# A change to a kernel

A Trainium2 kernel in raw Bass. Each change is traced through the code before it is run; then its result is given, and at the end why.

## The inputs

From the reference program:

~~~python
kernel_name = 'mk_gnn_ffn_d1_gnn_r8_7c9049'
~~~

The reference program's inputs, by name, type and shape:

~~~text
x: float32 [1250, 512]
src: int32 [20000]
dst: int32 [20000]
L0_gnn_W_self: float32 [512, 512]
L0_gnn_W_neigh: float32 [512, 512]
L0_gnn_bias: float32 [512]
L0_gnn_gamma: float32 [512]
L0_gnn_beta: float32 [512]
L0_ffn_router_w: float32 [64, 512]
L0_ffn_bias: float32 [64]
L0_ffn_shared_w_gate: float32 [2, 256, 512]
L0_ffn_shared_w_up: float32 [2, 256, 512]
L0_ffn_shared_w_down: float32 [2, 512, 256]
L0_ffn_w_gate: float32 [64, 256, 512]
L0_ffn_w_up: float32 [64, 256, 512]
L0_ffn_w_down: float32 [64, 512, 256]
~~~

## The kernel

This version passes the check below. Parts that the changes do not touch are left out, as marked.

~~~python
from contextlib import ExitStack
# ... lines 2 to 7 stand in the diff
U32 = mybir.dt.uint32
ALU = mybir.AluOpType
ACT = mybir.ActivationFunctionType
AX = mybir.AxisListType
P = 128
N, D, E, F = 1250, 512, 64, 256
TOPK = 6
SH = 2
CAP = N * TOPK * 2 // E
NT = -(-N // P)
NPAD = NT * P
LAST = N - (NT - 1) * P
DC, FC = D // P, F // P
EPS = 1e-5
EDGES, EP = 20000, 125
ET = EDGES // EP
EH = ET // 2
G = 8
NG = ET // G
DEG = NPAD - 1
# ... lines 28 to 37 stand in the diff
    def mark(self, ins):
        ins.then_inc(self.sem, 1)
        self.n += 1
    def wait(self):
        self.eng.wait_ge(self.sem, self.n)
# ... lines 43 to 47 left out
def gnn_moe(nc, x, src, dst, w_self, w_neigh, bias, gamma, beta, router_w, router_b,
            shared_gu, shared_down, expert_w, out):
    ctx = ExitStack()
    with ctx:
        def sb(name, shape, dt):
# ... lines 53 to 74 stand in the diff
        gamma_b = sb("gamma_b", [P, D], F32)
        beta_b = sb("beta_b", [P, D], F32)
        xn = sb("xn", [P, NT, D], F32)
# ... lines 78 to 82 left out
        wint = sb("wint", [1, 2, NG], I32)
# ... lines 84 to 91 stand in the diff
        counts = sb("counts", [P, NT, CW], F32)
# ... lines 93 to 98 left out
        xw = sb("xw", [P, D], F32)
# ... lines 100 to 104 left out
        def place_over(words):
            taken[0] += words
            assert taken[0] <= G * NPAD
# ... lines 108 to 114 stand in the diff
        tw_t = place_over(D).rearrange("p (c m) -> p c m", c=DC)
        ct = place_over(NT * P).rearrange("p (q m) -> p q m", q=NT)
        cw = place_over(NPAD)
        st1 = sb("st1", [P, 16], F32)
        st2 = sb("st2", [P, 16], F32)
        t_t = sb("t_t", [P, NT, D], F32)
        logits = sb("logits", [P, NT, E], F32)
# ... lines 122 to 125 left out
        v8 = sb("v8", [P, NT, 8], F32)
        lgw = sb("lgw", [P, E], F32)
# ... lines 128 to 133 stand in the diff
        mask = sb("mask", [P, E], BF16)
        msum = sb("msum", [P, E], BF16)
        slot = sb("slot", [P, TOPK], F32)
        keep = sb("keep", [P, TOPK], F32)
# ... lines 138 to 150 stand in the diff
        tokidx = sb("tokidx", [P, 2 * E], I32)
        cnt = sb("cnt", [1, E], F32)
        rank_f = sb("rank_f", [1, U + E], F32)
        rank = sb("rank", [1, U + E], I32)
# ... lines 155 to 170 stand in the diff
        s_cst = sem("consts_set")
# ... lines 172 to 175 left out
        s_past = {n: sem(f"past_{n}") for n in ("dve", "pe", "sp", "pool", "act")}
# ... lines 177 to 191 left out
        s_t, s_tst = sem("t_ready"), sem("t_stored")
        s_tT, s_tTc, s_lg, s_lgc = sem("t_T"), sem("t_T_copied"), sem("logits_done"), sem("logits_copied")
        s_tk = sem("t_T_kept")
        s_tt2 = sem("t_T_staged")
# ... lines 196 to 225 stand in the diff
            sp.dma_start(dst_i[:, :, :], dst.rearrange("(h t p) -> t h p", h=2, p=EP)).then_inc(s_dst, 16)
            sp.dma_start(src_i[:, :, :], src.rearrange("(h t p) -> t h p", h=2, p=EP)).then_inc(s_src, 16)
            sp.dma_start(xs[:, 0:NT - 1, :], x[0:(NT - 1) * P, :].rearrange("(t p) d -> p t d", p=P)).then_inc(s_x, 16)
            sp.wait_ge(s_xpad, 1)
            sp.dma_start(xs[0:LAST, NT - 1, :], x[(NT - 1) * P:N, :]).then_inc(s_x, 16)
            sp.dma_start(ws[:, :, :], w_self).then_inc(s_w, 16)
            sp.dma_start(wn[:, :, :], w_neigh).then_inc(s_wn, 16)
            sp.dma_start(rw[:, :, :], router_w).then_inc(s_rw, 16)
            for buf, vec in ((bias_b, bias), (gamma_b, gamma), (beta_b, beta), (rb, router_b)):
# ... lines 235 to 282 stand in the diff
            g.memset(xs[96:P, NT - 1, :], 0.0).then_inc(s_xpad, 1)
            pool.wait_ge(s_xpad, 1)
            g.memset(ident[:, :], 0.0).then_inc(s_idt, 1)
            g.memset(before[:, :], 1.0).then_inc(s_idt, 1)
# ... lines 287 to 291 left out
            g.iota(iota_h[:, :], [[1, CW]], base=0, channel_multiplier=0,
                   allow_small_or_imprecise_dtypes=True).then_inc(s_cst, 1)
# ... lines 294 to 296 left out
            for b in range(2):
                g.memset(hot_src[b][:, :, DEG:NPAD], 1.0).then_inc(s_hot0, 1)
            g.memset(counts[:, :, :], 0.0).then_inc(s_cc, 1)
            g.iota(iota_e[:, :], [[1, E]], base=0, channel_multiplier=0,
# ... lines 301 to 306 stand in the diff
            g.memset(zrow1[:, :], 0.0).then_inc(s_cst, 1)
            g.memset(rank_f[:, :], 0.0).then_inc(s_cst, 1)
            g.memset(zrows[:, :], 0.0).then_inc(s_z, 1)
            pool.wait_ge(s_xn, 1)
            g.tensor_copy(xw[:, :], xn[:, 0, :]).then_inc(s_xw, 1)
            with pool.Fori(1, NT) as w:
                pool.wait_ge(s_xT, w)
                g.tensor_copy(xw[:, :], xn[:, bass.ds(w, 1), :].rearrange("p a n -> p (a n)")).then_inc(s_xw, 1)
            with pool.Fori(0, NT) as w:
                pool.wait_ge(s_tTc, w + 1)
# ... lines 317 to 322 stand in the diff
                g.tensor_copy(idxb[h][s][:, :], tokidx[:, bass.ds(2 * e + h, 1)]).then_inc(e_idx, 1)
                pool.wait_ge(e_idx, 1)
# ... lines 325 to 357 stand in the diff
            pe.wait_ge(s_cst, 1)
# ... lines 359 to 478 left out
            def up_(w, par):
                if not isinstance(w, int) or w:
                    pe.wait_ge(s_hm, w)
# ... lines 482 to 488 stand in the diff
                gate_(w, par)
                if not first:
# ... lines 491 to 502 left out
            T.matmul(ps[:, 5, 0:P], zero_h[:, :], zero_h[:, :], start=False, stop=True,
                     skip_group_check=True).then_inc(s_tab, 1)
            pe.wait_ge(s_mask, NT + 1)
            T.matmul(ps[0:1, 6, 0:E], ones[:, 0:1], msum[:, :], start=True, stop=True).then_inc(s_cnt, 1)
            hidden_T(NT - 1)
            down(NT - 1)
# ... lines 509 to 548 stand in the diff
                r = [None, None] + r
                if first:
# ... lines 551 to 577 stand in the diff
            expert_body(E // U - 1, last=True)
        @block.scalar
        def _(act):
            A = nc.scalar
            def later(w):
                return not isinstance(w, int) or w > 0
            def flat(a):
                return a.rearrange("p a n -> p (a n)")
# ... lines 586 to 625 left out
            with act.Fori(1, NP) as k:
                roots(2 * k - 2)
                roots(2 * k - 1)
                neigh(k, 0)
# ... lines 630 to 635 stand in the diff
                    act.wait_ge(s_up, w - 1)
                A.activation(flat(tt2[par][:, :, :]), flat(t_t[:, bass.ds(w, 1), :]), ACT.Copy).then_inc(s_tt2, 1)
# ... lines 638 to 656 left out
            with act.Fori(1, NT // 2) as i:
                for par in range(2):
                    stage(2 * i + par, par)
# ... lines 660 to 704 stand in the diff
        def _(dve):
            V = nc.vector
            own = Steps(dve, dv)
            def later(w):
                return not isinstance(w, int) or w > 0
            def flat(a):
                return a.rearrange("p a n -> p (a n)")
# ... lines 712 to 730 left out
            own.mark(V.tensor_single_scalar(wint[:, 0, :], wint[:, 0, :], 7, ALU.arith_shift_right))
# ... lines 732 to 738 stand in the diff
            own.wait()
# ... lines 740 to 835 left out
            def tile(w):
# ... lines 837 to 853 left out
                V.tensor_scalar(tw[:, :], xrow, st2[:, 6:7], st2[:, 10:11], ALU.subtract, ALU.mult).then_inc(s_t, 1)
            def router(w):
                dve.wait_ge(s_tT, w + 1)
                if later(w):
# ... lines 858 to 884 stand in the diff
                own.wait()
                if later(w):
# ... lines 887 to 891 left out
            def place(w):
                ok = valid[:, bass.ds(w, 1)]
# ... lines 894 to 902 left out
                own.mark(V.scalar_tensor_tensor(out=lo[:, :], in0=half[:, :], scalar=float(-P), in1=slot[:, :],
                                                op0=ALU.mult, op1=ALU.add))
# ... lines 905 to 925 stand in the diff
# ... lines 926 to 928 left out
            def hidden(w):
# ... lines 930 to 933 left out
                V.tensor_tensor(hsh[:, :], ps[:, 1, :], sg[:, :], ALU.mult).then_inc(s_hm, 1)
            def base_row(w):
                xrow = flat(xs[:, bass.ds(w, 1), :])
# ... lines 937 to 942 stand in the diff
            own.restart()
            with dve.Fori(1, NT) as w:
# ... lines 945 to 950 left out
            own.mark(V.tensor_tensor(msum[:, :], msum[:, :], mask[:, :], ALU.add))
# ... lines 952 to 1038 stand in the diff
    import numpy as np
    import concourse.bacc as bacc
    from concourse.bass_utils import run_bass_kernel_spmd
    def chunks(a):
# ... lines 1043 to 1045 left out
    def rows(a):
        a = np.asarray(a)
        return a.reshape(-1, a.shape[-1]).T
    gu = np.concatenate([np.asarray(L0_ffn_w_gate), np.asarray(L0_ffn_w_up)], axis=1)
    gu = gu.transpose(0, 2, 1).reshape(E, DC, P, 2 * F).transpose(0, 2, 1, 3).reshape(E, P, DC * 2 * F)
    dn = np.asarray(L0_ffn_w_down).transpose(0, 2, 1).reshape(E, FC, P, D).transpose(0, 2, 1, 3).reshape(E, P, FC * D)
    sdn = np.asarray(L0_ffn_shared_w_down).transpose(0, 2, 1).reshape(SH * F, D)
    arrays = {
        "x": x, "src": src, "dst": dst,
        "w_self": chunks(t(L0_gnn_W_self)), "w_neigh": chunks(t(L0_gnn_W_neigh)),
        "bias": L0_gnn_bias, "gamma": L0_gnn_gamma, "beta": L0_gnn_beta,
        "router_w": chunks(t(L0_ffn_router_w)), "router_b": L0_ffn_bias,
        "shared_gu": chunks(np.concatenate([rows(L0_ffn_shared_w_gate), rows(L0_ffn_shared_w_up)], axis=1)),
# ... lines 1059 to 1063 left out
    for name in arrays:
        arrays[name] = np.ascontiguousarray(arrays[name])
        a = arrays[name]
# ... lines 1067 to 1070 stand in the diff
~~~

## The check

Each version is built for the chip and then run in the instruction-level simulator with its race detector on. The run must end, and the outputs must be finite and agree with the reference within bounds. A version can fail by a data race, a semaphore race, a deadlock, NaN or inf, wrong values, a read of memory that it has not written, or a refusal by the build. The simulator fills memory that was never written with NaN and refuses most reads of bytes that still belong to an earlier tile. The race detector takes semaphore waits and drains, with what follows from them, as order. Queue order serves between TensorE's matmuls and transposes, except in the row-tile case below; on another engine it does not order a compute instruction's write after an earlier compute instruction's read, whatever the distance. It also counts as data races, when nothing orders them, two engines on one PSUM bank and 32-partition quadrant, reads included; two matmuls from different row tiles of one tiling mode into one bank and quadrant; and two Pool instructions in which different Q7 cores both read or both write the same 16 partitions, the cores being counted from each operand's start partition. A wait on an engine's compute instruction covers its earlier compute instructions. Most reads of SBUF or PSUM bytes last written under another tensor's name are refused, padding included.

## Change 1, to the kernel above

~~~diff
--- before.py
+++ after.py
@@ -2,6 +2,7 @@
 import concourse.bass as bass
 from concourse import mybir
 F32 = mybir.dt.float32
+F32R = mybir.dt.float32r
 BF16 = mybir.dt.bfloat16
 F16 = mybir.dt.float16
 I32 = mybir.dt.int32
@@ -28,10 +29,12 @@
 CW = -(-(N + P) // 4) * 4
 NP = NT // 2
 assert NG == 2 * NT
-SLOTS = 2 * P
-ZROW = E * SLOTS
+TW = D + E
+ROWS = N + P
 U = 4
-WCOL = DC * 2 * F + FC * D
+WG = DC * 2 * F
+WCOL = WG + FC * D
+EARLY_REST = (G * NPAD + 2 * DC * D + NT * D) - (4 * WCOL + 8 * DC * P + 4 * FC * P + 4 * F)
 class Steps:
     def __init__(self, eng, sem):
         self.eng, self.sem, self.n = eng, sem, 0
@@ -53,22 +56,35 @@
             return ctx.enter_context(nc.sbuf_tensor(name, shape, dt))
         def sem(name):
             return ctx.enter_context(nc.semaphore(name))
-        t_dram = nc.dram_tensor("t_rows", [NPAD, D], F32).ap()
-        y_dram = nc.dram_tensor("y_rows", [ZROW + P, D], F32).ap()
+        t_dram = nc.dram_tensor("t_rows", [ROWS, TW], F32).ap()
         ps = ctx.enter_context(nc.psum_tensor("ps", [P, 8, 512], F32))
         acc = [ps[:, 3 * b:3 * b + 3, :].rearrange("p b n -> p (b n)") for b in range(2)]
+        with ExitStack() as early:
+            def sb_early(name, shape, dt):
+                return early.enter_context(nc.sbuf_tensor(name, shape, dt))
+            hot_all = sb_early("hot_all", [P, 2, G, NPAD], BF16)
+            ws = sb_early("ws", [P, DC, D], F32)
+            wn = sb_early("wn", [P, DC, D], F32)
+            xs = sb_early("xs", [P, NT, D], F32)
+        hot_src = [hot_all[0:EP, b, :, :] for b in range(2)]
+        w_hi = [sb(f"w_hi{b}", [P, WCOL], F32R) for b in range(2)]
+        w_lo = [sb(f"w_lo{b}", [P, WCOL], F32R) for b in range(2)]
+        xt = [[[sb(f"xt_{part}{h}_{b}", [P, DC, P], F32R) for b in range(2)] for h in range(2)] for part in ("hi", "lo")]
+        ht = [[sb(f"ht_{part}{h}", [P, FC, P], F32R) for h in range(2)] for part in ("hi", "lo")]
+        sil = [sb(f"sil{h}", [P, F], F32) for h in range(2)]
+        hh = [sb(f"hh{h}", [P, F], F32) for h in range(2)]
+        sb("early_rest", [P, EARLY_REST], F32)
         iota_h = sb("iota_h", [P, CW], F16)
         iota_e = sb("iota_e", [P, E], F32)
         ident = sb("ident", [P, P], F32)
         before = sb("before", [P, P], BF16)
         ones = sb("ones", [P, P], BF16)
         zero_h = sb("zero_h", [P, P], F16)
-        zrows = sb("zrows", [P, D], F32)
+        zrows = sb("zrows", [P, TW], F32)
         tok_f = sb("tok_f", [P, NT], F32)
+        tok1_f = sb("tok1_f", [P, NT], F32)
+        dump_f = sb("dump_f", [P, 1], F32)
         valid = sb("valid", [P, NT], F32)
-        xs = sb("xs", [P, NT, D], F32)
-        ws = sb("ws", [P, DC, D], F32)
-        wn = sb("wn", [P, DC, D], F32)
         rw = sb("rw", [P, DC, E], F32)
         rb = sb("rb", [P, E], F32)
         bias_b = sb("bias_b", [P, D], F32)
@@ -84,8 +100,6 @@
         wtab_f = sb("wtab_f", [1, 3, NG], F32)
         zrow1 = sb("zrow1", [1, E], F32)
         wtab = sb("wtab", [1, 3, NG], I32)
-        hot_all = sb("hot_all", [P, 2, G, NPAD], BF16)
-        hot_src = [hot_all[0:EP, b, :, :] for b in range(2)]
         hot_dst = [sb(f"hot_dst{b}", [EP, G, P], BF16) for b in range(2)]
         hot_more = sb("hot_more", [EP, G, P], BF16)
         dist = sb("dist", [EP, G, P], BF16)
@@ -108,7 +122,7 @@
             return over[:, taken[0] - words:taken[0]]
         wsg = place_over(DC * 2 * D).rearrange("p (c n) -> p c n", c=DC)
         nsum_t = place_over(DC * 2 * P).rearrange("p (c m) -> p c m", c=DC)
-        hn = place_over(D)
+        empty = place_over(2 * E)
         h0 = place_over(D)
         h1 = place_over(D)
         tw = place_over(D)
@@ -128,6 +142,7 @@
         v8w = sb("v8w", [P, 8], F32)
         i8 = sb("i8", [P, 8], U32)
         i6 = sb("i6", [P, TOPK], F32)
+        i6_all = sb("i6_all", [P, NT, TOPK], F32)
         ctf = ct[:, :, :].rearrange("p a n -> p (a n)")
         hot_e = ctf[:, 0:TOPK * E].rearrange("p (k e) -> p k e", k=TOPK)
         hot_s = ctf[:, TOPK * E:2 * TOPK * E].rearrange("p (k e) -> p k e", k=TOPK)
@@ -138,13 +153,11 @@
         half = sb("half", [P, TOPK], F32)
         lo = sb("lo", [P, TOPK], F32)
         hi = sb("hi", [P, TOPK], F32)
-        yrow = sb("yrow", [P, TOPK], F32)
-        yidx = sb("yidx", [P, NT, TOPK], I32)
         vm1 = sb("vm1", [P, NT], F32)
         ex6 = sb("ex6", [P, NT, TOPK], F32)
         zsum = sb("zsum", [P, 2, NT], F32)
         rden = sb("rden", [P, NT], F32)
-        gate = sb("gate", [P, NT, TOPK], F32)
+        gates = sb("gates", [P, NT, E], F32)
         hot_w = TOPK * P // 2
         hot_lo, hot_hi = (cw[:, q * hot_w:(q + 1) * hot_w].bitcast(F16).rearrange("p (k m) -> p k m", k=TOPK)
                           for q in range(2))
@@ -155,16 +168,9 @@
         cflat = counts[:, :, :].rearrange("p w n -> p (w n)")
         wbuf = [cflat[:, s * WCOL:(s + 1) * WCOL] for s in range(U)]
         idxb = [[sb(f"idx{h}_{s}", [P, 1], I32) for s in range(U)] for h in range(2)]
-        gx = [[xn[:, U * h + s, :] for s in range(U)] for h in range(2)]
-        xt = [ct[:, DC * h:DC * h + DC, :] for h in range(2)]
-        sil = [cw[:, F * h:F * h + F] for h in range(2)]
-        ht = [cw[:, F * (2 + h):F * (3 + h)].rearrange("p (c m) -> p c m", c=FC) for h in range(2)]
-        hh = [xw[:, F * h:F * h + F] for h in range(2)]
-        yb = [[t_t[:, U * h + s, :] for s in range(U)] for h in range(2)]
-        yg = [[xn[:, k, :] for k in range(TOPK)], None]
-        yg[1] = [t_t[:, k, :] for k in range(TOPK)]
-        cidx = [[sb(f"cidx{b}_{k}", [P, 1], I32) for k in range(TOPK)] for b in range(2)]
-        oacc = [tw, hn]
+        xflat = xn[:, :, :].rearrange("p w n -> p (w n)")
+        gx = [[xflat[:, (U * h + s) * TW:(U * h + s + 1) * TW] for s in range(U)] for h in range(2)]
+        yb = [[t_t[:, 2 * h + b, :] for b in range(2)] for h in range(2)]
         s_src, s_dst, s_x, s_w, s_wn, s_vec, s_rw = (sem(n) for n in (
             "src_in", "dst_in", "x_in", "w_self_in", "w_neigh_in", "vectors_in", "router_in"))
         s_gu, s_dn = sem("shared_gu_in"), sem("shared_down_in")
@@ -196,30 +202,29 @@
         s_ga, s_up, s_silu, s_hm = sem("gate_done"), sem("up_done"), sem("silu_done"), sem("hidden_done")
         s_hT, s_hTc, s_dw, s_base = sem("hidden_T"), sem("hidden_T_copied"), sem("down_done"), sem("base_ready")
         s_mask, s_pre = sem("mask_ready"), sem("prefix_done")
-        s_sub, s_exp = sem("logits_lowered"), sem("exps_done")
+        s_exp, s_gate, s_gst = sem("exps_done"), sem("gates_ready"), sem("gates_stored")
         s_z = sem("zrows_set")
-        s_zf = sem("second_rows_zeroed")
+        s_rest = sem("spare_rows_zeroed")
+        s_bst = sem("base_stored")
         s_hl, s_tab, s_cnt = sem("table_hot"), sem("table_added"), sem("tokens_counted")
         s_rank, s_tok = sem("rank_known"), sem("tokens_listed")
         e_w = [sem(f"expert_w_in{s}") for s in range(U)]
+        e_wh, e_wl = sem("weights_high"), sem("weights_low")
         e_idx = sem("expert_idx_copied")
         e_gx = [sem(f"rows_in{s}") for s in range(U)]
         e_gx2 = sem("second_rows_in")
         e_xT = sem("rows_T"), sem("second_rows_T")
-        e_xTc = sem("rows_T_copied"), sem("second_rows_T_copied")
+        e_xh = sem("rows_T_high"), sem("second_rows_T_high")
+        e_xl = sem("rows_T_low"), sem("second_rows_T_low")
         e_gu = sem("gate_up"), sem("second_gate_up")
         e_si = sem("silu"), sem("second_silu")
         e_h = sem("hidden"), sem("second_hidden")
         e_hT = sem("hid_T"), sem("second_hid_T")
-        e_hTc = sem("hid_T_copied"), sem("second_hid_T_copied")
+        e_hh = sem("hid_T_high"), sem("second_hid_T_high")
+        e_hl = sem("hid_T_low"), sem("second_hid_T_low")
         e_y = sem("y"), sem("second_y")
-        e_yc = sem("y_copied"), sem("second_y_copied")
-        e_st = [sem(f"y_stored{s}") for s in range(U)]
-        e_st2 = sem("zero_and_second_y_stored")
-        s_out = [sem(f"out_stored{b}") for b in range(2)]
-        c_idx = sem("combine_idx_copied")
-        c_y = [[sem(f"y_in{b}_{k}") for k in range(TOPK)] for b in range(2)]
-        c_acc = sem("combined")
+        e_yc = sem("y_scaled"), sem("second_y_scaled")
+        e_sc = sem("y_added")
         block = ctx.enter_context(nc.Block())
         @block.sync
         def _(sp):
@@ -235,48 +240,31 @@
                 v = vec.rearrange("(a n) -> a n", a=1)
                 sp.dma_start(buf[:, :], v.broadcast_to([P, v.shape[1]])).then_inc(s_vec, 16)
             sp.wait_ge(s_z, 1)
-            sp.dma_start(y_dram[ZROW:ZROW + P, :], zrows[:, :]).then_inc(e_st2, 16)
-            halves = y_dram[0:ZROW, :].rearrange("(e h p) d -> p h e d", h=2, p=P)
-            for q in range(4):
-                sp.dma_start(halves[:, 1, q * E // 4:(q + 1) * E // 4, :],
-                             zrows[:, :].rearrange("p (a d) -> p a d", a=1).broadcast_to([P, E // 4, D])).then_inc(s_zf, 16)
+            sp.dma_start(t_dram[NPAD:ROWS, :], zrows[0:ROWS - NPAD, :]).then_inc(s_rest, 16)
+            sp.dma_start(out[NPAD:ROWS, :], zrows[0:ROWS - NPAD, 0:D]).then_inc(s_rest, 16)
             sp.wait_ge(s_cc, NG + 1)
             sp.dma_start(wsg[:, :, :], shared_gu).then_inc(s_gu, 16)
             sp.wait_ge(s_self, NT)
             sp.dma_start(wsd[:, :, :], shared_down).then_inc(s_dn, 16)
             with sp.Fori(0, NT) as w:
                 sp.wait_ge(s_t, w + 1)
-                sp.dma_start(t_dram[bass.ds(w * P, P), :], tw).then_inc(s_tst, 16)
+                sp.dma_start(t_dram[bass.ds(w * P, P), 0:D], tw).then_inc(s_tst, 16)
             sp.wait_ge(s_ns, 2 * NP)
             for s in range(U):
                 sp.dma_start(wbuf[s], expert_w[s]).then_inc(e_w[s], 16)
-            def expert_io(i, load):
+            sp.wait_ge(s_gate, 1)
+            sp.dma_start(t_dram[0:NPAD, D:TW].rearrange("(w p) e -> p w e", p=P), gates[:, :, :]).then_inc(s_gst, 16)
+            with sp.Fori(0, NT) as w:
+                sp.wait_ge(s_base, w + 1)
+                sp.dma_start(out[bass.ds(w * P, P), :], xs[:, bass.ds(w, 1), :].rearrange("p a n -> p (a n)")).then_inc(s_bst, 16)
+            with sp.Fori(0, E // U - 1) as i:
                 for s in range(U):
-                    e = i * U + s
-                    r0 = sp.value_load(rank[0:1, bass.ds(e + U - 1, 1)], min_val=0, max_val=E)
-                    r1 = sp.value_load(rank[0:1, bass.ds(e + U, 1)], min_val=0, max_val=E)
-                    sp.wait_ge(e_yc[0], e + 2)
-                    sp.dma_start(y_dram[bass.ds(e * SLOTS, P), :], yb[0][s]).then_inc(e_st[s], 16)
-                    with sp.If(r1 > r0):
-                        sp.wait_ge(e_yc[1], r1 + 1)
-                        sp.dma_start(y_dram[bass.ds(e * SLOTS + P, P), :], yb[1][s]).then_inc(e_st2, 16)
-                    if load:
-                        sp.dma_start(wbuf[s], expert_w[bass.ds(e + U, 1), :, :].rearrange("a p n -> (a p) n")
-                                     ).then_inc(e_w[s], 16)
-                    with sp.If(r1 > r0):
-                        sp.wait_ge(e_st2, r1 * 16 + 16)
-                        sp.sem_inc(s_past["sp"], 1)
-            sp.wait_ge(s_rank, 1)
-            sp.wait_ge(s_zf, 64)
-            with sp.Fori(0, E // U - 1) as i:
-                expert_io(i, True)
-            expert_io(E // U - 1, False)
-            for w in range(NT):
-                sp.wait_ge(c_acc, (w + 1))
-                rows = P if w < NT - 1 else LAST
-                sp.dma_start(out[w * P:w * P + rows, :], oacc[w % 2][0:rows, :]).then_inc(s_out[w % 2], 16)
-            for b in range(2):
-                sp.wait_ge(s_out[b], 16 * (NT // 2))
+                    sp.wait_ge(e_wl, 2 * (i * U + s) + 2)
+                    sp.dma_start(wbuf[s], expert_w[bass.ds((i + 1) * U + s, 1), :, :].rearrange("a p n -> (a p) n")
+                                 ).then_inc(e_w[s], 16)
+            second = sp.value_load(rank[0:1, U + E - 1:U + E], min_val=0, max_val=E)
+            sp.wait_ge(e_sc, 16 * E + second * 16)
+            sp.sem_inc(s_past["sp"], 1)
         @block.gpsimd
         def _(pool):
             g = nc.gpsimd
@@ -301,6 +289,10 @@
                    allow_small_or_imprecise_dtypes=True).then_inc(s_cst, 1)
             g.iota(tok_f[:, :], [[P, NT]], base=0, channel_multiplier=1,
                    allow_small_or_imprecise_dtypes=True).then_inc(s_cst, 1)
+            g.iota(tok1_f[:, :], [[P, NT]], base=1, channel_multiplier=1,
+                   allow_small_or_imprecise_dtypes=True).then_inc(s_cst, 1)
+            g.iota(dump_f[:, :], [[1, 1]], base=N + 1, channel_multiplier=1,
+                   allow_small_or_imprecise_dtypes=True).then_inc(s_cst, 1)
             g.memset(ones[:, :], 1.0).then_inc(s_cst, 1)
             g.memset(zero_h[:, :], 0.0).then_inc(s_cst, 1)
             g.memset(msum[:, :], 0.0).then_inc(s_cst, 1)
@@ -317,6 +309,8 @@
                 g.tensor_copy(t_t[:, bass.ds(w, 1), :].rearrange("p a n -> p (a n)"),
                               tw_t.rearrange("p c m -> p (c m)")).then_inc(s_tk, 1)
             pool.wait_ge(s_tst, 16 * NT)
+            pool.wait_ge(s_gst, 16)
+            pool.wait_ge(s_rest, 32)
             pool.wait_ge(s_tok, 1)
             pool.wait_ge(s_rank, 1)
             def gather(e, s, h, done):
@@ -325,33 +319,43 @@
                 pool.sem_inc(e_idx, -1)
                 g.indirect_dma_start(gx[h][s], None, t_dram, bass.IndirectOffsetOnAxis(ap=idxb[h][s][:, :], axis=0)
                                      ).then_inc(done, 16)
-            with pool.Fori(0, E // U) as i:
+            def gather_both(e, s, r0, r1):
+                gather(e, s, 0, e_gx[s])
+                with pool.If(r1 > r0):
+                    with pool.If(r0 > 0):
+                        pool.wait_ge(e_gx2, r0 * 16)
+                        pool.sem_inc(s_past["pool"], 1)
+                    gather(e, s, 1, e_gx2)
+            def add(h, s, count):
+                if count is not None:
+                    pool.wait_ge(e_sc, count * 16)
+                pool.sem_inc(s_past["pool"], 1)
+                g.indirect_dma_start(out, bass.IndirectOffsetOnAxis(ap=idxb[h][s][:, :], axis=0), yb[h][s % 2], None,
+                                     compute_op=ALU.add).then_inc(e_sc, 16)
+            def add_both(e, s, r0, r1):
+                pool.wait_ge(e_yc[0], e + 2)
+                add(0, s, None if isinstance(e, int) and e == 0 else e + r0)
+                with pool.If(r1 > r0):
+                    pool.wait_ge(e_yc[1], r1 + 1)
+                    add(1, s, e + 1 + r0)
+            def expert_body(i, first=False):
+                r = [pool.value_load(rank[0:1, bass.ds(i * U + j, 1)], min_val=0, max_val=E) for j in range(2 * U)]
                 for s in range(U):
-                    e = i * U + s
-                    pool.wait_ge(e_xT[0], e + 1)
-                    gather(e, s, 0, e_gx[s])
-                    ro = pool.value_load(rank[0:1, bass.ds(e, 1)], min_val=0, max_val=E)
-                    r0 = pool.value_load(rank[0:1, bass.ds(e + U - 1, 1)], min_val=0, max_val=E)
-                    r1 = pool.value_load(rank[0:1, bass.ds(e + U, 1)], min_val=0, max_val=E)
-                    with pool.If(r1 > r0):
-                        pool.wait_ge(e_xT[1], ro + 1)
-                        gather(e, s, 1, e_gx2)
-                        pool.wait_ge(e_gx2, r1 * 16)
+                    if not first:
+                        pool.wait_ge(e_sc, (i * U + s - U + 1 + r[s]) * 16)
                         pool.sem_inc(s_past["pool"], 1)
-            for s in range(U):
-                pool.wait_ge(e_st[s], 16 * (E // U))
-            second = pool.value_load(rank[0:1, U + E - 1:U + E], min_val=0, max_val=E)
-            pool.wait_ge(e_st2, second * 16 + 16)
-            pool.sem_inc(s_past["pool"], 1)
-            for w in range(NT):
-                b = w % 2
-                for k in range(TOPK):
-                    if w >= 2:
-                        pool.wait_ge(c_acc, w - 1)
-                    g.tensor_copy(cidx[b][k][:, :], yidx[:, w, k:k + 1]).then_inc(c_idx, 1)
-                    pool.wait_ge(c_idx, w * TOPK + k + 1)
-                    g.indirect_dma_start(yg[b][k], None, y_dram, bass.IndirectOffsetOnAxis(ap=cidx[b][k][:, :], axis=0)
-                                         ).then_inc(c_y[b][k], 16)
+                    gather_both(i * U + s, s, r[U + s - 1], r[U + s])
+                    if first and s == U - 1:
+                        pool.wait_ge(s_bst, 16 * NT)
+                        pool.sem_inc(s_past["pool"], 1)
+                    if s == U - 1 or not first:
+                        add_both(i * U + s - U + 1, (s + 1) % U, r[s], r[s + 1])
+            expert_body(0, first=True)
+            with pool.Fori(1, E // U) as i:
+                expert_body(i)
+            r = [pool.value_load(rank[0:1, U + E - U + j:U + E - U + j + 1], min_val=0, max_val=E) for j in range(U)]
+            for s in range(1, U):
+                add_both(E - U + s, s, r[s - 1], r[s])
         @block.tensor
         def _(pe):
             T = nc.tensor
@@ -482,7 +486,7 @@
                 project(1, tt2[par], wsg[:, :, D:2 * D], s_up)
             pe.wait_ge(s_gu, 16)
             pe.wait_ge(s_dn, 16)
-            pe.wait_ge(s_cst, 10)
+            pe.wait_ge(s_cst, 12)
             pe.wait_ge(s_lgc, NT)
             T.matmul(ps[:, 5, 0:P], zero_h[:, :], zero_h[:, :], start=True, stop=False, skip_group_check=True)
             def shared(w, par, first=False):
@@ -509,40 +513,45 @@
             pe.wait_ge(s_base, NT)
             pe.wait_ge(s_tok, 1)
             pe.wait_ge(s_rank, 1)
-            pe.sem_inc(e_xT[0], U)
-            pe.sem_inc(e_xT[1], 1)
+            for h in range(2):
+                for q in (e_gu, e_hT, e_y):
+                    pe.sem_inc(q[h], 1)
             def rows_T(h, s, n):
-                pe.wait_ge(e_xTc[h], n)
+                pe.wait_ge(e_xl[h], n)
                 for c in range(DC):
                     m = T.transpose(ps[:, 4 * h, c * P:(c + 1) * P], gx[h][s][:, c * P:(c + 1) * P], ident[:, :])
                 m.then_inc(e_xT[h], 1)
+            def three_passes(bank, a, b, chunks, column):
+                for c in range(chunks):
+                    for p, (i, j) in enumerate(((0, 0), (0, 1), (1, 0))):
+                        m = T.matmul(ps[:, bank, :], a[i][:, c, :], b[j][:, column + c * D:column + (c + 1) * D],
+                                     start=(c == 0 and p == 0), stop=(c == chunks - 1 and p == 2))
+                return m
             def gate_up(h, s, n):
-                pe.wait_ge(e_xTc[h], n + 1)
+                pe.wait_ge(e_xl[h], n + 1)
                 pe.wait_ge(e_h[h], n)
-                for c in range(DC):
-                    m = T.matmul(ps[:, 4 * h + 1, :], xt[h][:, c, :], wbuf[s][:, c * 2 * F:(c + 1) * 2 * F],
-                                 start=(c == 0), stop=(c == DC - 1))
-                m.then_inc(e_gu[h], 1)
+                three_passes(4 * h + 1, [x[h][s % 2] for x in xt], [w_hi[s % 2], w_lo[s % 2]], DC, 0).then_inc(e_gu[h], 1)
             def hid_T(h, n):
                 pe.wait_ge(e_h[h], n + 1)
-                pe.wait_ge(e_hTc[h], n)
+                pe.wait_ge(e_hl[h], n)
                 for c in range(FC):
                     m = T.transpose(ps[:, 4 * h + 2, c * P:(c + 1) * P], hh[h][:, c * P:(c + 1) * P], ident[:, :])
                 m.then_inc(e_hT[h], 1)
             def down_y(h, s, n):
-                pe.wait_ge(e_hTc[h], n + 1)
+                pe.wait_ge(e_hl[h], n + 1)
                 pe.wait_ge(e_yc[h], n)
-                o = DC * 2 * F
-                for c in range(FC):
-                    m = T.matmul(ps[:, 4 * h + 3, :], ht[h][:, c, :], wbuf[s][:, o + c * D:o + (c + 1) * D],
-                                 start=(c == 0), stop=(c == FC - 1))
-                m.then_inc(e_y[h], 1)
+                three_passes(4 * h + 3, [x[h] for x in ht], [w_hi[s % 2], w_lo[s % 2]], FC, WG).then_inc(e_y[h], 1)
             def rows_T_both(e, s, turn_no, r0, r1):
                 pe.wait_ge(e_gx[s], turn_no * 16)
                 rows_T(0, s, e + 1)
                 with pe.If(r1 > r0):
                     pe.wait_ge(e_gx2, r1 * 16)
                     rows_T(1, s, r1)
+            def down_both(e, s, r0, r1):
+                pe.wait_ge(e_wl, 2 * e + 2)
+                down_y(0, s, e + 1)
+                with pe.If(r1 > r0):
+                    down_y(1, s, r1)
             def expert_body(i, first=False, last=False):
                 r = [pe.value_load(rank[0:1, bass.ds(i * U + j, 1)], min_val=0, max_val=E)
                      for j in range(2, U + (U if last else U + 1))]
@@ -551,27 +560,19 @@
                     rows_T_both(0, 0, 1, r[U - 1], r[U])
                 for s in range(U):
                     e = i * U + s
-                    pe.wait_ge(e_w[s], (i + 1) * 16)
+                    if not (last and s == U - 1):
+                        rows_T_both(e + 1, (s + 1) % U, i + 1 + (s + 1) // U, r[U + s], r[U + s + 1])
+                    pe.wait_ge(e_wl, 2 * e + 1)
                     gate_up(0, s, e + 1)
                     with pe.If(r[U + s] > r[U + s - 1]):
                         gate_up(1, s, r[U + s])
                     if not (first and s == 0):
-                        hid_T(0, e)
-                        with pe.If(r[U + s - 1] > r[U + s - 2]):
-                            hid_T(1, r[U + s - 1])
-                    if not (last and s == U - 1):
-                        rows_T_both(e + 1, (s + 1) % U, i + 1 + (s + 1) // U, r[U + s], r[U + s + 1])
-                    if not (first and s == 0):
-                        down_y(0, (s - 1) % U, e)
-                        with pe.If(r[U + s - 1] > r[U + s - 2]):
-                            down_y(1, (s - 1) % U, r[U + s - 1])
+                        down_both(e - 1, (s - 1) % U, r[U + s - 2], r[U + s - 1])
+                    hid_T(0, e + 1)
+                    with pe.If(r[U + s] > r[U + s - 1]):
+                        hid_T(1, r[U + s])
                 if last:
-                    hid_T(0, E)
-                    with pe.If(r[2 * U - 1] > r[2 * U - 2]):
-                        hid_T(1, r[2 * U - 1])
-                    down_y(0, U - 1, E)
-                    with pe.If(r[2 * U - 1] > r[2 * U - 2]):
-                        down_y(1, U - 1, r[2 * U - 1])
+                    down_both(E - 1, U - 1, r[2 * U - 2], r[2 * U - 1])
             expert_body(0, first=True)
             with pe.Fori(1, E // U - 1) as i:
                 expert_body(i)
@@ -630,6 +631,9 @@
                 neigh(k, 1)
             roots(NT - 2)
             roots(NT - 1)
+            act.wait_ge(s_lgc, NT)
+            A.activation(flat(gates[:, :, :]), flat(logits[:, :, :]), ACT.Exp).then_inc(s_exp, 1)
+            A.activation(flat(ex6[:, :, :]), flat(ex6[:, :, :]), ACT.Exp).then_inc(s_exp, 1)
             def stage(w, par):
                 act.wait_ge(s_tk, w + 1)
                 if not isinstance(w, int) or w >= 2:
@@ -660,45 +664,77 @@
                     silu(2 * i + par)
                     hidden_T(2 * i + par - 1)
             hidden_T(NT - 1)
-            act.wait_ge(s_sub, 1)
-            A.activation(flat(logits[:, :, :]), flat(logits[:, :, :]), ACT.Exp).then_inc(s_exp, 1)
-            A.activation(flat(ex6[:, :, :]), flat(ex6[:, :, :]), ACT.Exp).then_inc(s_exp, 1)
+            act.wait_ge(s_dw, NT)
+            act.wait_ge(s_tab, NT + 1)
             act.wait_ge(s_rank, 1)
-            act.sem_inc(e_yc[0], 1)
-            act.sem_inc(e_yc[1], 1)
+            act.wait_ge(s_base, NT)
+            for h in range(2):
+                for q in (e_yc,):
+                    act.sem_inc(q[h], 1)
+            def w_high(e, s, n, lo, hi, used, r):
+                act.wait_ge(e_w[s], n * 16)
+                if r is not None:
+                    act.wait_ge(used[0], e)
+                    act.wait_ge(used[1], r + 1)
+                A.activation(w_hi[s % 2][:, lo:hi], wbuf[s][:, lo:hi], ACT.Copy).then_inc(e_wh, 1)
+            def x_high(h, s, n, gu):
+                act.wait_ge(e_xT[h], n)
+                act.wait_ge(e_gu[h], gu)
+                A.activation(flat(xt[0][h][s % 2][:, :, :]), ps[:, 4 * h, :], ACT.Copy).then_inc(e_xh[h], 1)
             def e_silu(h, n):
-                act.wait_ge(e_gu[h], n)
+                act.wait_ge(e_gu[h], n + 1)
                 act.wait_ge(e_h[h], n)
-                A.activation(sil[h], ps[:, 4 * h + 1, 0:F], ACT.Silu).then_inc(e_si[h], 1)
-            def y_copy(h, s, n):
+                A.activation(sil[h][:, :], ps[:, 4 * h + 1, 0:F], ACT.Silu).then_inc(e_si[h], 1)
+            def h_high(h, n):
+                act.wait_ge(e_hT[h], n + 1)
                 act.wait_ge(e_y[h], n)
-                A.activation(yb[h][s], ps[:, 4 * h + 3, :], ACT.Copy).then_inc(e_yc[h], 1)
-            def y_both(e, s, turn_no, r):
-                if later(turn_no):
-                    act.wait_ge(e_st[s], turn_no * 16)
-                y_copy(0, s, e + 1)
-                with act.If(r[2] > r[1]):
-                    act.wait_ge(e_st2, r[0] * 16 + 16)
-                    y_copy(1, s, r[2])
+                A.activation(flat(ht[0][h][:, :, :]), ps[:, 4 * h + 2, 0:F], ACT.Copy).then_inc(e_hh[h], 1)
+            def y_scaled(h, e, s, n):
+                act.wait_ge(e_y[h], n + 1)
+                A.activation(yb[h][s % 2], ps[:, 4 * h + 3, :], ACT.Copy, scale=gx[h][s][:, bass.ds(D + e, 1)]
+                             ).then_inc(e_yc[h], 1)
+            def y_both(e, s, added, r0, r1):
+                if added:
+                    act.wait_ge(e_sc, (e - 1 + added[0]) * 16)
+                y_scaled(0, e, s, e + 1)
+                with act.If(r1 > r0):
+                    if added:
+                        act.wait_ge(e_sc, (e - 1 + added[1]) * 16)
+                    y_scaled(1, e, s, r1)
             def expert_body(i, first=False, last=False):
-                r = [act.value_load(rank[0:1, bass.ds(i * U + j, 1)], min_val=0, max_val=E) for j in range(2 * U)]
+                r = [act.value_load(rank[0:1, bass.ds(i * U + j, 1)], min_val=0, max_val=E)
+                     for j in range(0, U + (U if last else U + 1))]
                 if first:
-                    before_first = None
-                else:
-                    before_first = act.value_load(rank[0:1, bass.ds(i * U - 1, 1)], min_val=0, max_val=E)
-                r = [before_first] + r
+                    act.wait_ge(s_bst, 16 * NT)
+                    w_high(0, 0, 1, 0, WG, e_gu, None)
+                    w_high(0, 0, 1, WG, WCOL, e_y, None)
+                    x_high(0, 0, 1, 1)
+                    with act.If(r[U] > r[U - 1]):
+                        x_high(1, 0, r[U], r[U - 1] + 1)
                 for s in range(U):
                     e = i * U + s
+                    s1 = (s + 1) % U
+                    before = None if first and s == 0 else r[U + s - 1]
+                    if not (last and s == U - 1):
+                        x_high(0, s1, e + 2, e + 1)
+                        with act.If(r[U + s + 1] > r[U + s]):
+                            x_high(1, s1, r[U + s + 1], r[U + s - 1] + 1)
+                        w_high(e + 1, s1, i + 1 + (s + 1) // U, 0, WG, e_gu, before)
                     e_silu(0, e + 1)
-                    with act.If(r[U + s + 1] > r[U + s]):
-                        e_silu(1, r[U + s + 1])
+                    with act.If(r[U + s] > r[U + s - 1]):
+                        e_silu(1, r[U + s])
                     if not (first and s == 0):
-                        y_both(e - 1, (s - 1) % U, (i if s else i - 1), (r[s], r[U + s - 1], r[U + s]))
+                        y_both(e - 1, (s - 1) % U, None if first and s <= 2 else (r[U + s - 4], r[U + s - 3]),
+                               r[U + s - 2], r[U + s - 1])
+                    h_high(0, e + 1)
+                    with act.If(r[U + s] > r[U + s - 1]):
+                        h_high(1, r[U + s])
+                    if not (last and s == U - 1):
+                        w_high(e + 1, s1, i + 1 + (s + 1) // U, WG, WCOL, e_y, before)
                 if last:
-                    y_both(E - 1, U - 1, i, (r[U], r[2 * U - 1], r[2 * U]))
+                    y_both(E - 1, U - 1, (r[2 * U - 4], r[2 * U - 3]), r[2 * U - 2], r[2 * U - 1])
             expert_body(0, first=True)
-            expert_body(1)
-            with act.Fori(2, E // U - 1) as i:
+            with act.Fori(1, E // U - 1) as i:
                 expert_body(i)
             expert_body(E // U - 1, last=True)
         @block.vector
@@ -732,7 +768,7 @@
             own.wait()
             own.mark(V.tensor_copy(wtab_f[:, 1, :], wint[:, 0, :]))
             own.wait()
-            dve.wait_ge(s_cst, 10)
+            dve.wait_ge(s_cst, 12)
             own.mark(V.tensor_tensor_scan(wtab_f[:, 2, :], zrow1[:, 0:NG], wtab_f[:, 1, :], 0.0, ALU.add, ALU.add))
             own.wait()
             own.mark(V.tensor_tensor(wtab_f[:, 2, :], wtab_f[:, 2, :], wtab_f[:, 1, :], ALU.subtract))
@@ -858,27 +894,24 @@
                     dve.wait_ge(s_tk, w)
                 V.tensor_copy(flat(tw_t[:, :, :]), ps[:, 3, :]).then_inc(s_tTc, 1)
                 dve.wait_ge(s_lg, w + 1)
-                V.tensor_tensor(flat(logits[:, bass.ds(w, 1), :]), ps[:, 4, 0:E], rb[:, :], ALU.add).then_inc(s_lgc, 1)
+                own.mark(V.tensor_tensor(lgw[:, :], ps[:, 4, 0:E], rb[:, :], ALU.add))
+                own.wait()
+                own.mark(V.max(v8w[:, :], lgw[:, :]))
+                own.wait()
+                own.mark(V.max_index(i8[:, :], v8w[:, :], lgw[:, :]))
+                own.mark(V.tensor_scalar(flat(ex6[:, bass.ds(w, 1), :]), v8w[:, 0:TOPK], v8w[:, 0:1], None, ALU.subtract))
+                own.mark(V.tensor_scalar(flat(logits[:, bass.ds(w, 1), :]), lgw[:, :], v8w[:, 0:1], None, ALU.subtract))
+                own.wait()
+                V.tensor_copy(flat(i6_all[:, bass.ds(w, 1), :]), i8[:, 0:TOPK]).then_inc(s_lgc, 1)
+                dve.wait_ge(s_lgc, w + 1)
             own.restart()
             with dve.Fori(0, NT) as w:
                 tile(w)
                 router(w)
                 own.restart()
             def choose(w):
-                lg = flat(logits[:, bass.ds(w, 1), :])
-                v = flat(v8[:, bass.ds(w, 1), :])
                 ok, okm = valid[:, bass.ds(w, 1)], vm1[:, bass.ds(w, 1)]
-                dve.wait_ge(s_lgc, w + 1)
-                own.mark(V.tensor_copy(lgw[:, :], lg))
-                own.wait()
-                own.mark(V.max(v8w[:, :], lgw[:, :]))
-                own.wait()
-                own.mark(V.max_index(i8[:, :], v8w[:, :], lgw[:, :]))
-                own.mark(V.tensor_copy(v, v8w[:, :]))
-                own.wait()
-                own.mark(V.tensor_copy(i6[:, :], i8[:, 0:TOPK]))
-                own.wait()
-                own.mark(V.tensor_scalar(i6[:, :], i6[:, :], ok, okm, ALU.mult, ALU.add))
+                own.mark(V.tensor_scalar(i6[:, :], flat(i6_all[:, bass.ds(w, 1), :]), ok, okm, ALU.mult, ALU.add))
                 own.wait()
                 own.mark(V.tensor_tensor(hot_e[:, :, :], iota_e[:, :].rearrange("p (a e) -> p a e", a=1).broadcast_to([P, TOPK, E]),
                                          i6[:, :].rearrange("p (k a) -> p k a", a=1).broadcast_to([P, TOPK, E]), ALU.is_equal))
@@ -905,21 +938,15 @@
                 own.mark(V.scalar_tensor_tensor(out=hi[:, :], in0=i6[:, :], scalar=2.0, in1=half[:, :],
                                                 op0=ALU.mult, op1=ALU.add))
                 own.wait()
-                own.mark(V.scalar_tensor_tensor(out=yrow[:, :], in0=hi[:, :], scalar=float(P), in1=lo[:, :],
-                                                op0=ALU.mult, op1=ALU.add))
-                own.wait()
-                own.mark(V.scalar_tensor_tensor(out=yrow[:, :], in0=yrow[:, :], scalar=float(-ZROW), in1=keep[:, :],
-                                                op0=ALU.add, op1=ALU.mult))
                 own.mark(V.scalar_tensor_tensor(out=hi[:, :], in0=hi[:, :], scalar=1.0, in1=keep[:, :],
                                                 op0=ALU.add, op1=ALU.mult))
                 own.wait()
-                own.mark(V.tensor_scalar(flat(yidx[:, bass.ds(w, 1), :]), yrow[:, :], float(ZROW), None, ALU.add))
                 own.mark(V.tensor_scalar(hi[:, :], hi[:, :], -1.0, None, ALU.add))
                 own.wait()
                 if later(w):
                     dve.wait_ge(s_tab, w)
                 for k in range(TOPK):
-                    own.mark(V.tensor_scalar(hot_lo[:, k, :], iota_h[:, 0:P], lo[:, k:k + 1], tok_f[:, bass.ds(w, 1)],
+                    own.mark(V.tensor_scalar(hot_lo[:, k, :], iota_h[:, 0:P], lo[:, k:k + 1], tok1_f[:, bass.ds(w, 1)],
                                              ALU.is_equal, ALU.mult))
                     m = V.tensor_scalar(hot_hi[:, k, :], iota_h[:, 0:P], hi[:, k:k + 1], None, ALU.is_equal)
                     if k < TOPK - 1:
@@ -937,6 +964,17 @@
                 dve.wait_ge(s_dw, w + 1)
                 V.scalar_tensor_tensor(out=xrow, in0=ps[:, 3, :], scalar=1.0 / SH, in1=xrow,
                                        op0=ALU.mult, op1=ALU.add).then_inc(s_base, 1)
+            dve.wait_ge(s_exp, 2)
+            own.mark(V.tensor_reduce(zsum[:, 0, :], gates[:, :, :], AX.X, ALU.add))
+            own.mark(V.tensor_reduce(zsum[:, 1, :], ex6[:, :, :], AX.X, ALU.add))
+            own.wait()
+            own.mark(V.scalar_tensor_tensor(out=rden[:, :], in0=zsum[:, 0, :], scalar=1e-9, in1=zsum[:, 1, :],
+                                            op0=ALU.mult, op1=ALU.add))
+            own.wait()
+            own.mark(V.reciprocal(rden[:, :], rden[:, :]))
+            own.wait()
+            V.tensor_tensor(gates[:, :, :], gates[:, :, :],
+                            rden[:, :].rearrange("p (w a) -> p w a", a=1).broadcast_to([P, NT, E]), ALU.mult).then_inc(s_gate, 1)
             choose(0)
             place(0)
             hidden(0)
@@ -952,87 +990,68 @@
             own.wait()
             dve.sem_inc(s_mask, 1)
             dve.wait_ge(s_tab, NT + 1)
-            V.tensor_copy(tokidx[:, :], ps[:, 5, 0:2 * E]).then_inc(s_tok, 1)
+            own.mark(V.tensor_scalar(empty[:, :], ps[:, 5, 0:2 * E], 0.0, dump_f[:, :], ALU.is_equal, ALU.mult))
+            own.wait()
+            V.scalar_tensor_tensor(out=tokidx[:, :], in0=ps[:, 5, 0:2 * E], scalar=-1.0, in1=empty[:, :],
+                                   op0=ALU.add, op1=ALU.add).then_inc(s_tok, 1)
             dve.wait_ge(s_cnt, 1)
             own.mark(V.tensor_scalar(cnt[:, :], ps[0:1, 6, 0:E], float(P), None, ALU.is_gt))
             own.wait()
             own.mark(V.tensor_tensor_scan(rank_f[:, U:U + E], zrow1[:, :], cnt[:, :], 0.0, ALU.add, ALU.add))
             own.wait()
             V.tensor_copy(rank[:, :], rank_f[:, :]).then_inc(s_rank, 1)
+            dve.wait_ge(s_rank, 1)
             base_row(NT - 1)
-            for q in (e_xTc, e_h, e_hTc):
+            for q in (e_xl, e_h, e_hl):
                 for h in range(2):
                     dve.sem_inc(q[h], 1)
-            top = v8[:, :, 0:1]
-            own.mark(V.tensor_tensor(logits[:, :, :], logits[:, :, :], top.broadcast_to([P, NT, E]), ALU.subtract))
-            V.tensor_tensor(ex6[:, :, :], v8[:, :, 0:TOPK], top.broadcast_to([P, NT, TOPK]), ALU.subtract).then_inc(s_sub, 1)
-            dve.wait_ge(s_exp, 2)
-            own.mark(V.tensor_reduce(zsum[:, 0, :], logits[:, :, :], AX.X, ALU.add))
-            own.mark(V.tensor_reduce(zsum[:, 1, :], ex6[:, :, :], AX.X, ALU.add))
-            own.wait()
-            own.mark(V.scalar_tensor_tensor(out=rden[:, :], in0=zsum[:, 0, :], scalar=1e-9, in1=zsum[:, 1, :],
-                                            op0=ALU.mult, op1=ALU.add))
-            own.wait()
-            own.mark(V.reciprocal(rden[:, :], rden[:, :]))
-            own.wait()
-            own.mark(V.tensor_tensor(gate[:, :, :], ex6[:, :, :],
-                                     rden[:, :].rearrange("p (w a) -> p w a", a=1).broadcast_to([P, NT, TOPK]), ALU.mult))
-            own.wait()
-            def rows_T(h, n):
-                dve.wait_ge(e_xT[h], n + (U if h == 0 else 1))
-                if h == 1 or later(n - 1):
-                    dve.wait_ge(e_h[h], n)
-                V.tensor_copy(flat(xt[h][:, :, :]), ps[:, 4 * h, :]).then_inc(e_xTc[h], 1)
+            def w_low(s, n, lo, hi):
+                dve.wait_ge(e_wh, n)
+                V.tensor_tensor(w_lo[s % 2][:, lo:hi], wbuf[s][:, lo:hi], w_hi[s % 2][:, lo:hi].bitcast(F32), ALU.subtract
+                                ).then_inc(e_wl, 1)
+            def x_low(h, s, n):
+                dve.wait_ge(e_xh[h], n)
+                V.tensor_tensor(flat(xt[1][h][s % 2][:, :, :]), ps[:, 4 * h, :], flat(xt[0][h][s % 2][:, :, :]).bitcast(F32),
+                                ALU.subtract).then_inc(e_xl[h], 1)
             def hid(h, n):
                 dve.wait_ge(e_si[h], n)
-                dve.wait_ge(e_hTc[h], n)
-                V.tensor_tensor(hh[h], ps[:, 4 * h + 1, F:2 * F], sil[h], ALU.mult).then_inc(e_h[h], 1)
-            def hid_T(h, n):
                 dve.wait_ge(e_hT[h], n)
-                dve.wait_ge(e_yc[h], n)
-                V.tensor_copy(flat(ht[h][:, :, :]), ps[:, 4 * h + 2, 0:F]).then_inc(e_hTc[h], 1)
+                V.tensor_tensor(hh[h][:, :], ps[:, 4 * h + 1, F:2 * F], sil[h][:, :], ALU.mult).then_inc(e_h[h], 1)
+            def h_low(h, n):
+                dve.wait_ge(e_hh[h], n)
+                V.tensor_tensor(flat(ht[1][h][:, :, :]), ps[:, 4 * h + 2, 0:F], flat(ht[0][h][:, :, :]).bitcast(F32),
+                                ALU.subtract).then_inc(e_hl[h], 1)
             def expert_body(i, first=False, last=False):
                 r = [dve.value_load(rank[0:1, bass.ds(i * U + j, 1)], min_val=0, max_val=E)
-                     for j in range(2, U + (U if last else U + 1))]
-                r = [None, None] + r
+                     for j in range(U - 1, U + (U if last else U + 1))]
+                r = [None] * (U - 1) + r
                 if first:
-                    rows_T(0, 1)
+                    w_low(0, 1, 0, WG)
+                    w_low(0, 2, WG, WCOL)
+                    x_low(0, 0, 1)
                     with dve.If(r[U] > r[U - 1]):
-                        rows_T(1, r[U])
+                        x_low(1, 0, r[U])
                 for s in range(U):
                     e = i * U + s
-                    if not (first and s == 0):
-                        hid_T(0, e)
-                        with dve.If(r[U + s - 1] > r[U + s - 2]):
-                            hid_T(1, r[U + s - 1])
+                    s1 = (s + 1) % U
+                    if not (last and s == U - 1):
+                        x_low(0, s1, e + 2)
+                        with dve.If(r[U + s + 1] > r[U + s]):
+                            x_low(1, s1, r[U + s + 1])
+                        w_low(s1, 2 * e + 3, 0, WG)
                     hid(0, e + 1)
                     with dve.If(r[U + s] > r[U + s - 1]):
                         hid(1, r[U + s])
+                    h_low(0, e + 1)
+                    with dve.If(r[U + s] > r[U + s - 1]):
+                        h_low(1, r[U + s])
                     if not (last and s == U - 1):
-                        rows_T(0, e + 2)
-                        with dve.If(r[U + s + 1] > r[U + s]):
-                            rows_T(1, r[U + s + 1])
-                if last:
-                    hid_T(0, E)
-                    with dve.If(r[2 * U - 1] > r[2 * U - 2]):
-                        hid_T(1, r[2 * U - 1])
+                        w_low(s1, 2 * e + 4, WG, WCOL)
             expert_body(0, first=True)
             with dve.Fori(1, E // U - 1) as i:
                 expert_body(i)
             expert_body(E // U - 1, last=True)
-            for w in range(NT):
-                b = w % 2
-                if w >= 2:
-                    dve.wait_ge(s_out[b], 16 * (w // 2))
-                for k in range(TOPK):
-                    dve.wait_ge(c_y[b][k], 16 * (w // 2 + 1))
-                    m = V.scalar_tensor_tensor(out=oacc[b][:, :], in0=yg[b][k], scalar=gate[:, w, k:k + 1],
-                                               in1=xs[:, w, :] if k == 0 else oacc[b][:, :], op0=ALU.mult, op1=ALU.add)
-                    if k < TOPK - 1:
-                        own.mark(m)
-                        own.wait()
-                m.then_inc(c_acc, 1)
-_OUT = ((N, D), "float32")
+_OUT = ((ROWS, D), "float32")
 def kernel(x, src, dst, L0_gnn_W_self, L0_gnn_W_neigh, L0_gnn_bias, L0_gnn_gamma, L0_gnn_beta, L0_ffn_router_w,
            L0_ffn_bias, L0_ffn_shared_w_gate, L0_ffn_shared_w_up, L0_ffn_shared_w_down, L0_ffn_w_gate, L0_ffn_w_up,
            L0_ffn_w_down):
@@ -1067,4 +1086,4 @@
         args.append(nc.dram_tensor(name, a.shape, mybir.dt.from_np(a.dtype), kind="ExternalInput").ap())
     args.append(nc.dram_tensor("out", _OUT[0], F32, kind="ExternalOutput").ap())
     gnn_moe(nc, *args)
-    return run_bass_kernel_spmd(nc, [arrays], core_ids=[0]).results[0]["out"]
+    return run_bass_kernel_spmd(nc, [arrays], core_ids=[0]).results[0]["out"][:N]
~~~

### Trace

1. Inventory of the diff.
- Constants: `TW`=576, `ROWS`=1378, `WG`=2048, `WCOL`=3072, `EARLY_REST`.
- Allocation: `hot_all, ws, wn, xs` go in an `early` stack; `w_hi, w_lo, xt, ht, sil, hh, early_rest` follow it.
- DRAM: `t_dram` gains gate columns; `y_dram` goes and `out` has 1378 rows.
- `empty` replaces `hn`; `gates`, `i6_all`, `tok1_f`, `dump_f` are new; `gx` takes rows of 576 in `xn`, `yb` four rows of `t_t`.
- SP stores gates and base rows, then reloads weights. Pool gathers and scatter-adds under `e_sc`.
- PE does three fp32r passes. ACT makes high parts and DVE low parts.
- Top-k moves into `router`, the gate softmax moves earlier, and `tokidx` is computed with dump rows.

2. Space. The early words are 10240+4096+5120=19456. The late ones are 4*3072+4096+1024+1024=18432, so `EARLY_REST`=1024 and the sums match. Outside it, `gates` adds 640 words, `zrows` 64 and `i6_all` 60, against about 126 in `gate`, `yidx` and `yrow`; growth is small. `gx` needs 8*576=4608 of 5120 words, and `wbuf` 12288 of 13800.

3. Overlay. From the early base, `w_hi0` is words 0-3071, `w_hi1` 3072-6143, `w_lo0` 6144-9215, `w_lo1` 9216-12287, `xt` to 16383, `ht` to 17407, then `sil`, `hh`. Every late buffer is written whole before its reader: `w_high` in two parts plus `w_low`, `x_high`/`x_low` flat, `h_high`/`h_low` flat. No read under a stale name follows.

4. Who may still use the early bytes? ACT first waits `s_dw` NT, `s_tab` NT+1, `s_rank` 1, `s_base` NT, then `s_bst` 160. The first two cover PE reads of `wsg` and `hot_lo`; `s_rank` covers the DVE read of `empty`; `s_bst` covers the `xs` stores. The late DVE writers wait on `e_wh`, `e_xh`, `e_si` or `e_hh`, so they inherit these.

5. One reader is less direct: the store of `tw`, counted by `s_tst`. If the carve starts at `hot_all`, as its `G * NPAD` bound suggests, `tw` is words 6272-6783, inside `w_lo0`. Only Pool visibly waits 16*NT on `s_tst`, and `w_low(0, 1, 0, WG)` does not depend on Pool. The store and the base stores are both 128-partition SP transfers, so each spreads over all 16 DMA engines. The Trainium skill's DMA page says a completion increment lands after every earlier write of that engine. Full `s_bst` therefore implies the older store finished on the chip. Whether the detector grants this is not printed, and the tile's own waits lie in left-out lines. This remains a risk, not a shown failure.

6. Token lists. `ps` holds token+1, or 0 when empty; `tok1_f` reaches 1280, exact in fp16. An empty slot gives -1+(1251+p)=1250+p, at most 1377, inside `ROWS`. Indices within one scatter are distinct: a token occurs once per expert and dump rows differ by partition. Rows 1250-1279 get padded t and gates; 1280-1377 come from `zrows`. Pool waits `s_tst` 160, `s_gst` 16 and `s_rest` 32 before gathering.

7. Does accumulation into `out` overlap? Expert 0 is added after `s_bst` 160, with no `e_sc` wait needed. Expert e waits `(e + r0) * 16`, and its second half `(e + 1 + r0) * 16`, which count all earlier adds. With `first`, s=3, the call uses e=0 and r[3], r[4], the ranks before and after expert 0. At i=1, s=0 it is e=1, slot 1, r[0]=rank[4], also right. The adds are strictly serial, so no `e_sc` value can be made by mixed completions.

8. Slot reuse. Before gathering expert 4, Pool waits 1+rank[4] adds: expert 0 is finished with `idxb` and, through `e_yc`, with its gate in `gx`. `yb` has two rows per half. For expert 2 ACT waits 1+r[3], then 1+r[4] for a second half: exactly expert 0's adds. In the last body expert 63 waits 62+r[4], with r[4] the rank through 60, plus the second-half form; both count through 61.

9. Weights. Expert e+1's gate part waits `e_gu` >= e+1 (initial 1 plus gate_up 0..e-1) and second halves through e-1; that is the last use of the buffer of that parity. The down part uses `e_y` alike. `e_wh` runs 1,2 then 2e+3, 2e+4. SP reloads `wbuf[s]` after `e_wl` 2e+2, when both readers have finished.

10. PSUM. `rows_T` waits for the previous `x_low`, and DVE's reader waits `e_xh`. `gate_up` waits `e_h` n, `hid_T` waits `e_hl` n, `down_y` waits `e_yc` n. Each bank thus passes PE, ACT, DVE, PE in turn, and halves use banks 0-3 and 4-7. The startup PE waits on `s_base`, `s_tok`, `s_rank` close the older reads.

11. Could these orders form a ring? At e, PE does transpose e+1, gate_up e, down e-1, hid_T e. ACT does x high e+1, weight high e+1 (needing gate_up e-1), SiLU e, y e-1, hidden high e, down weights e+1. DVE supplies x low, weight low, hidden and hidden low in that order. Each need is already issued upstream. Y of expert 2 needs add 0; Pool issues it after gather 3, which does not need PE. At the last expert, PE finishes hid_T before down and ACT finishes hidden high before y. No ring appears.

12. Earlier softmax. ACT waits `s_lgc` NT before both exps; visible router producers are DVE, Pool and PE, and PE's shared phase comes afterwards. `gates` is exp(logit-max) over all experts, divided by the top-six sum plus 1e-9 of the whole, as before. `choose` writes `i6` only after later waits in `place` cover its old readers. The two new iotas raise the visible `s_cst` waits from 10 to 12.

13. Operands. The fp32r halves are written as F32R by ACT and DVE and both matmul operands have that dtype. Each DVE subtraction has at most one PSUM tensor. Accumulating DMA is on Pool, where the Trainium skill permits it.

14. Forecast: the counters and values agree, so a pass is likelier. The riskiest access is `w_low` over `tw`; `act.wait_ge(s_bst, 16 * NT)` closes it through DMA completion order. If that is not credited, the failure would be a data race.

Verdict before the run: it passes the check (chance of passing: 63 in 100).

### Result

The version passed the check.

## Why change 1 passed

A near version failed with a data race:

~~~text
RaceCondition: Single-core race (core 0)
WRITE(idx0_0) without proper synchronization with prior op READ(idx0_0) that updates y_added to 16, but this WRITE only waited on y_added >= 0.
Prior Instruction I-439 :  PL DMACopy out=[dt.float32@out_set:[[512, 1378], [1, 512]]] in=[dt.float32@t_t_set:[[5120, 128], [1, 512]], dt.int32@idx0_0_set:[[1, 128], [1, 1]], R[Pool_last_index_437]] queue=qPoolDynamic mode=Copy oob_is_err=True cce_op=AluOpType.add single_packet=False ant_dge_precooked=False  update:S[y_added]+=16
Current Instruction I-581 :  PL TensorCopy out=[dt.int32@idx0_0_set:[[1, 128], [1, 1]]] in=[dt.int32@tokidx_set:R[Pool_tmp_586][[128, 128], [1, 1]]]  update:S[expert_idx_copied]++1
~~~

From that version to this one:

~~~diff
--- before.py
+++ after.py
@@ -342,4 +342,7 @@
                 r = [pool.value_load(rank[0:1, bass.ds(i * U + j, 1)], min_val=0, max_val=E) for j in range(2 * U)]
                 for s in range(U):
+                    if not first:
+                        pool.wait_ge(e_sc, (i * U + s - U + 1 + r[s]) * 16)
+                        pool.sem_inc(s_past["pool"], 1)
                     gather_both(i * U + s, s, r[U + s - 1], r[U + s])
                     if first and s == U - 1:
~~~

The near version breaks in reuse of the index tile. `idxb[h][s]` serves both the gather and the later scatter-add of an expert, and four experts later `g.tensor_copy(idxb[h][s][:, :], ...)` rewrites it.

In the first body Pool gathers experts 0 to 3, then issues the add of expert 0, which reads `idx0_0`. The next body starts with the gather of expert 4 in the same slot. `add_both` waits `e_yc` before issuing the add, so expert 0's rows in `gx` are already used. Nothing there waits for the expert's last add to finish.

The line that does is `pool.wait_ge(e_sc, (i * U + s - U + 1 + r[s]) * 16)`. At i=1, s=0 it is (1 + r[0])*16, and r[0] is `rank[4]`, the second halves through expert 0. It counts every add of expert 0.

The near version differs by that guard alone. Its message names the pair: I-439, the accumulating DMA that reads `idx0_0` and brings `y_added` to 16, and I-581, the TensorCopy that rewrites `idx0_0` having waited only for 0. The rule comes from the message and the check's terms: a compute instruction's write on Pool needs a wait or an explicit drain that covers the completion of the earlier read, and issue order on Pool does not supply it. Harm on the chip is not run.

The trace in hindsight. The forecast was right. Step 8 decided it: "Before gathering expert 4, Pool waits 1+rank[4] adds" names the wait and `idxb`, exactly what the near version lacked. Step 14 ranked `w_low` over `tw` as riskier; the near run broke at `idx0_0`.

Step 10 is false in "Each bank thus passes PE, ACT, DVE, PE in turn". Banks 3 and 7 pass from PE to ACT and back; `y_scaled` is their one reader, and `down_y` waits `e_yc`.

Step 5 placed `tw` by a guess about the carve and rested on DMA completion order, since the tile's own waits are left out. Its "does not depend on Pool" holds only for Pool's `s_tst` wait: ACT's `stage` waits `s_tk`, which Pool raises. The result settles that the checker accepts the `tw` reuse, not which line orders it. The wait in `place` that step 12 names is printed: `own.wait()` follows the op that forms `hi` from `i6`.

To carry over. When an index tile read by a scatter DMA is refilled in a rotation, check that the refill waits on the completion count of that slot's last scatter, conditional second halves included, and not merely on the scatter having been issued.
